# A change to a kernel

A Trainium2 kernel in raw Bass. Each change is traced through the code before it is run; then its result is given, and at the end why.

## The inputs

The reference program's inputs, by name, type and shape:

~~~text
x: float32 [8, 512, 256]
ctx_1024: float32 [8, 512, 256]
L0_attn_Wq: float32 [256, 256]
L0_attn_bq: float32 [256]
L0_attn_Wk: float32 [256, 256]
L0_attn_bk: float32 [256]
L0_attn_Wv: float32 [256, 256]
L0_attn_bv: float32 [256]
L0_attn_Wp: float32 [256, 256]
L0_attn_bp: float32 [256]
L0_xattn_W_Q: float32 [16, 256, 64]
L0_xattn_W_K: float32 [16, 256, 64]
L0_xattn_W_V: float32 [16, 256, 64]
L0_xattn_W_O: float32 [16, 64, 256]
L0_xattn_b_Q: float32 [16, 64]
L0_xattn_b_K: float32 [16, 64]
L0_xattn_b_V: float32 [16, 64]
L0_xattn_b_O: float32 [256]
L0_ffn_Wg: float32 [8, 256]
L0_ffn_W1: float32 [8, 512, 256]
L0_ffn_b1: float32 [8, 512]
L0_ffn_W2: float32 [8, 512, 256]
L0_ffn_b2: float32 [8, 512]
L0_ffn_W3: float32 [8, 256, 512]
L0_ffn_b3: float32 [8, 256]
~~~

## The kernel

This version passes the check below. Parts that the changes do not touch are left out, as marked.

~~~python
from contextlib import ExitStack
import numpy as np
import concourse.bass as bass
from concourse import mybir
F32 = mybir.dt.float32
F32R = mybir.dt.float32r
BF16 = mybir.dt.bfloat16
FP8 = mybir.dt.float8e4
U32 = mybir.dt.uint32
I32 = mybir.dt.int32
ALU = mybir.AluOpType
ACT = mybir.ActivationFunctionType
AX_X = mybir.AxisListType.X
P = 128
NB, SEQ, DIM = 8, 512, 256
TOK = NB * SEQ
TT = SEQ // P
DC = DIM // P
LIN_D = 16
HEADS, HD = 16, 64
PAIRS = HEADS // 2
INNER = HEADS * HD
UNITS = HEADS * TT
ORDER = (3, 0, 2, 1)
NE, FF, TOPK = 8, 512, 2
# ... lines 26 to 33 stand in the diff
DEPTH = 4
LOOK = 6
BUFS = 8
EPS = 1e-5
# ... lines 38 to 44 stand in the diff
    t = np.zeros((P, C_COLS), np.float32)
    t[:, C_IDENT:C_IDENT + P] = r == c
    t[:, C_TRI:C_TRI + P] = r < c
# ... lines 48 to 57 stand in the diff
    t[:, C_LANE + 6] = -0.5
    t[:, C_LANE + 7] = -0.5
    return t
def unit(u):
    return u // (2 * TT), ORDER[u // 2 % TT], u % 2
def at(i, per, k):
# ... lines 64 to 70 stand in the diff
class Round:
    def __init__(self, i, base, norms, own=True, tail=True, ahead=True):
        self.i, self.base = i, base
        self.own, self.tail, self.ahead = own, tail, ahead
        self.tail_norm, self.ahead_norm = norms, norms + (1 if tail else 0)
        self.table = sorted(TABLE_OWN * own + TABLE_TAIL * tail + TABLE_NEXT * ahead)
    def number(self, job, k=0):
        return self.base + [(j, n) for _, j, n in self.table if j not in "KQ"].index((job, k))
    def slot(self, u):
        return [(job, k) for s, job, k in self.table if s == u]
def in_bank7(table):
    return sum(job not in "KQ" for _, job, _ in table)
PER_ROUND = in_bank7(TABLE_OWN + TABLE_TAIL + TABLE_NEXT)
# ... lines 84 to 89 left out
    return Round(0, in_bank7(TABLE_NEXT), 1, tail=False)
# ... lines 91 to 94 left out
def epilogue():
    return Round(NB, NB * PER_ROUND - in_bank7(TABLE_TAIL), 2 * NB - 1, own=False, ahead=False)
PRODUCTS = NB * PER_ROUND
# ... lines 98 to 103 stand in the diff
            return ctx.enter_context(nc.sbuf_tensor(name, shape, dt))
        def sem(name):
            return ctx.enter_context(nc.semaphore(name))
        PS = ctx.enter_context(nc.psum_tensor("PS", [P, 8, 512], F32))
        cst = sb("cst", [P, C_COLS])
        ident = cst[:, C_IDENT:C_IDENT + P]
# ... lines 110 to 117 stand in the diff
        wOH, wOL = (w3L[:, 8 * SEQ + n * PAIRS * DIM:8 * SEQ + (n + 1) * PAIRS * DIM].rearrange("p (a b) -> p a b", b=DIM)
                    for n in range(2))
        hTH, hTL = (sb(name, [P, FF], F32R) for name in ("hTH", "hTL"))
        ARENA = 32 * 1024
        arena = sb("arena", [P, ARENA])
        used = [0, 0]
        def view(stage, *shape, dt=F32):
            n = int(np.prod(shape)) * (4 if dt in (F32, U32, I32) else 2 if dt == BF16 else 1) // 4
            a = used[stage]
            used[stage] += n
            assert used[stage] <= ARENA, used
            v = arena[:, a:a + n]
            if dt != F32:
                v = v.bitcast(dt)
            if len(shape) > 1:
                names = "abc"[:len(shape)]
                v = v.rearrange(f"p ({' '.join(names)}) -> p {' '.join(names)}",
                                **dict(zip(names[1:], shape[1:])))
            return v
# ... lines 137 to 163 left out
        PT = [view(0, TT, SEQ) for _ in range(4)]
        wO_raw = PT[0].rearrange("p a b -> p (a b)").rearrange("p (a b) -> p a b", b=DIM)
        stage_w = [prob[:, n * BUFS // 2:(n + 1) * BUFS // 2].rearrange("p a b -> p (a b)") for n in range(2)]
        w1_sb, w2_sb = view(1, NE * DC * FF), view(1, NE * DC * FF)
        w3_raw = w1_sb
# ... lines 169 to 197 stand in the diff
        xgT = view(1, 2, DIM)
        g_s, v_s = view(1, 2, FF), view(1, 2, FF)
        silu_s, h_s = view(1, 2, FF), view(1, 2, FF)
        yo = view(1, 2, DIM)
        used[1] = 0
# ... lines 203 to 205 left out
        s_const, s_wq, s_wlin, s_wo = sem("const_in"), sem("wq_in"), sem("lin_weights_in"), sem("wo_in")
        s_wraw = [sem(f"raw_weights_in{q}") for q in range(4)]
        s_w3, s_w12 = sem("w3_in"), sem("w12_in")
        s_wOH, s_wOL, r_w3h, r_w3l = sem("wO_rounded"), sem("wO_rest"), sem("w3_rounded"), sem("w3_rest")
        s_cb, s_wexp, s_wmag, s_wadd, s_wcvt = sem("consts_bf16"), sem("w_exponents"), sem("w_magic"), sem("w_added"), sem("w_rounded")
        s_nbQ, s_wscaled = sem("scaled_bQ"), sem("scaled_WQ")
        s_xT, s_xr, s_cT, s_x2out = sem("xT_in"), sem("x_rows_in"), sem("ctx_in"), sem("x2_out")
        p7, x7 = sem("bank7_mm"), sem("bank7_read")
        d_z = sem("Z_rest")
        p_kq, a_h, d_l = sem("KQ_mm"), sem("KQ_rounded"), sem("KQ_rest")
        p_s, p_t, p_z = sem("score_mm"), sem("probT_mm"), sem("z_mm")
        a_k, a_e, a_t = sem("k_exp_relu"), sem("exp_done"), sem("probT0_sb")
        d_kf, d_qf, d_ce, d_cm = sem("k_feat"), sem("q_feat"), sem("ctx_exponents"), sem("ctx_magic")
# ... lines 219 to 227 stand in the diff
        m_xt, m_xs, m_g, m_v, m_ht, m_o = sem("xgT_mm"), sem("xgT_sb"), sem("g_mm"), sem("v_mm"), sem("hT_mm"), sem("o_mm")
        m_hl, m_gb, m_vb, m_si_, m_h, m_hs, m_yo = sem("hT_rest"), sem("g_bias"), sem("v_bias"), sem("silu"), sem("h_sb"), sem("hT_sb"), sem("yo_sb")
        c_mix, c_sum, c_pre, c_st, c_mv, c_ve, c_rs, c_o = sem("mix_half"), sem("mix_plus_x2"), sem("mix_pre"), sem("mix_stats"), sem("mix_mv"), sem("mix_ve"), sem("mix_rstd"), sem("mix_out")
        s_passed = sem("waits_passed")
# ... lines 232 to 240 left out
        ds = bass.ds
# ... lines 242 to 244 left out
        def _(sp):
# ... lines 246 to 267 left out
            sp.dma_start(bQ_c, bQ.rearrange("(c p) -> p c", p=P), allow_slow_non_contiguous=True).then_inc(s_wo, 16)
# ... lines 269 to 274 stand in the diff
            sp.wait_ge(g_cq, 1)
# ... lines 276 to 286 left out
            sp.wait_ge(x7, last_round().number("V", PAIRS - 1) + 1)
# ... lines 288 to 299 left out
            sp.wait_ge(x7, PRODUCTS)
# ... lines 301 to 304 left out
            sp.dma_start(b3_b, b3.partition_broadcast(P)).then_inc(s_w12, 16)
# ... lines 306 to 311 stand in the diff
                a, n, h = i * GT * P, GT * P, i % DEPTH
                sp.dma_start(yy[:, h], y_d[a * TOPK:(a + n) * TOPK, :]
                             .rearrange("(a p j) d -> p a (j d)", p=P, j=TOPK)).then_inc(c_in[h], 16)
# ... lines 315 to 326 left out
        def _(pe):
            mm = nc.tensor.matmul
            B6, B7 = PS[:, 6, :], PS[:, 7, :]
# ... lines 330 to 341 left out
            def vTk(r):
# ... lines 343 to 390 left out
            def x2T(r, k):
                pe.wait_ge(d_x2, at(r.i, TT, 0))
                for t in range(TT):
                    last = nc.tensor.transpose(B7[:, t * P:(t + 1) * P], x1_s[:, t, k * P:(k + 1) * P], ident)
                return last
            def gate(r):
                for t in range(TT):
                    for k in range(DC):
# ... lines 399 to 404 stand in the diff
                    wait_past(pe, d_l, r.i, 2 * PAIRS, kq_events(job, k) - 1)
                    (proj_k if job == "K" else proj_q)(r, k).then_inc(p_kq, 1)
                    return
                if r.tail or r.number(job, k) > 0:
                    pe.wait_ge(x7, r.number(job, k))
                if job == "V":
                    last = proj_v(r, k)
                elif job == "wo":
                    last = out_rows(r, k)
                elif job == "x2T":
# ... lines 415 to 420 stand in the diff
                    last = kv_rows(r, k)
                elif job == "vTk":
                    last = vTk(r)
                elif job == "vTkWp":
# ... lines 425 to 430 left out
            def scores(r, u):
                p, t, _ = unit(u)
# ... lines 433 to 487 left out
            for u in range(0, LOOK, 2):
                scores(prologue(), UNITS + u)
# ... lines 490 to 492 left out
            run(last_round())
# ... lines 494 to 510 stand in the diff
                pe.wait_ge(m_in[h], at(nth, 16, 16))
                for k in range(DC):
                    last = nc.tensor.transpose(PS[:, 0, k * P:(k + 1) * P], xg[:, h, k * P:(k + 1) * P], ident)
# ... lines 514 to 530 left out
            def down(e, s, nth, h, bank_read, value):
                pe.wait_ge(bank_read, value)
                pe.wait_ge(m_hl, at(s, 1, 1))
                wH, wL = (w[:, ds(e * (FC * DIM), FC * DIM)] for w in (w3H, w3L))
                for f in range(FC):
                    for n, (h_part, w_part) in enumerate(((hTH, wH), (hTH, wL), (hTL, wH))):
# ... lines 537 to 543 stand in the diff
            up_g(e, *tile(0, 0))
# ... lines 545 to 547 left out
            with pe.Fori(0, (MOE_TILES - 1) // 2) as u:
# ... lines 549 to 560 left out
        def _(act):
            A = nc.scalar.activation
            B6, B7 = PS[:, 6, :], PS[:, 7, :]
# ... lines 564 to 633 left out
            act.wait_ge(p7, epilogue().number("wo", TT - 1) + 1)
            def round_w3(e):
                part = slice(e * FC * DIM, (e + 1) * FC * DIM)
                A(w3H[:, part], w3_raw[:, part], ACT.Copy).then_inc(r_w3h, 1)
            for e in range(NE // 2):
                round_w3(e)
            for _, job, k in epilogue().table:
                read(epilogue(), job, k)
                if (job, k) == ("x2T", 0):
# ... lines 643 to 656 stand in the diff
            def hidden(s, nth, h):
                act.wait_ge(m_ht, at(s, 1, 1))
                A(hTH[:, :], PS[:, 5, :], ACT.Copy).then_inc(m_hs, 1)
            silu(*tile(0, 0))
            with act.Fori(0, (MOE_TILES - 1) // 2) as u:
# ... lines 662 to 665 left out
            for i in range(GROUPS):
# ... lines 667 to 669 left out
                for t in range(GT):
                    A(zz[:, i % DEPTH, t, :], yy[:, i % DEPTH, t, 0:DIM], ACT.Copy,
                      scale=gates[:, 0, i * GT + t:i * GT + t + 1]).then_inc(c_mix, 1)
        @block.vector
        def _(ve):
            V = nc.vector
            def row_stats(t, pre, st, pre_done, value, done_st):
                ve.wait_ge(pre_done, value)
                V.bn_stats(st[:, t, 0:6], pre[:, t, :]).then_inc(done_st, 1)
            def mean_var(t, st, mvt, done_st, value, done_mv):
                wait_alone(ve, done_st, value)
# ... lines 681 to 687 stand in the diff
                    ve.wait_ge(a_h, at(r.i, 2 * PAIRS, kq_events(job, k)))
                    V.scalar_tensor_tensor(low[:, k % 2, :], B6, bias[:, k:k + 1], high[:, k % 2, :].bitcast(F32),
                                           ALU.add, ALU.subtract).then_inc(d_l, 1)
                    return
                if job == "wo":
# ... lines 693 to 695 left out
                ve.wait_ge(p7, r.number(job, k) + 1)
                if job == "V":
                    V.tensor_tensor(V_s[:, k % 2], B7.rearrange("p (a b) -> p a b", b=P),
                                    bV_b[:, k * P:(k + 1) * P].unsqueeze(1).to_broadcast([P, TT, P]), ALU.add).then_inc(x7, 1)
# ... lines 700 to 707 stand in the diff
                    V.tensor_tensor(bd_s, B7[:, 0:DIM].rearrange("p (a b) -> p a b", b=P),
                                    cst[:, C_BLOCK:C_BLOCK + P].unsqueeze(1).to_broadcast([P, DC, P]), ALU.mult).then_inc(x7, 1)
                else:
                    V.tensor_tensor(xr_s[:, 2 * k:2 * k + 2, :], B7.rearrange("p (a b) -> p a b", b=DIM),
                                    xr_s[:, 2 * k:2 * k + 2, :], ALU.add).then_inc(x7, 1)
            def q_feature(r, m):
                ve.wait_ge(x7, r.number("q", m) + 1)
                V.scalar_tensor_tensor(q_s[:, m, :], q_s[:, m, :], 1.0, rq_s, ALU.min, ALU.add).then_inc(d_qf, 1)
            def k_feature(r, t):
                ve.wait_ge(a_k, at(r.i, TT, TT + t + 1))
                V.scalar_tensor_tensor(kv_s[:, t, 0:DIM], ek_s, 1.0, rk_s, ALU.min, ALU.add).then_inc(d_kf, 1)
# ... lines 719 to 752 left out
            def row_min(r, u):
                n = (unit(u)[1] + 1) * P
                ve.wait_ge(p_s, at(r.i, UNITS, u + 1))
                b = u % BUFS
                wait_past(ve, p_t, r.i, UNITS, u - BUFS + 1)
                V.tensor_tensor_reduce(prob[:, b, 0:n], PS[:, u % 4, 0:n], cst[:, C_MASK + SEQ - n:C_MASK + SEQ], 1.0, 3.0 * FAR,
                                       ALU.add, ALU.min, smin[:, b:b + 1]).then_inc(d_min, 1)
            def row_inv(r, u):
                ve.wait_ge(a_e, at(r.i, UNITS, u + 1))
                V.reciprocal(sinv[:, u % BUFS:u % BUFS + 1], ssum[:, u % BUFS:u % BUFS + 1]).then_inc(d_inv, 1)
# ... lines 763 to 768 stand in the diff
                    if u + LOOK - 2 < UNITS or r.ahead:
                        row_inv(r, u + LOOK - 2)
                    for job, k in r.slot(u - 1):
                        if job not in ("K", "Q"):
# ... lines 773 to 777 left out
                    if e == 1:
                        ve.wait_ge(p_t, at(r.i, UNITS, u + 1))
                        V.tensor_copy(PT[2 * (p % 2) + 1][:, 0:t + 1, t * P:(t + 1) * P],
                                      PS[:, 5, 0:(t + 1) * P].rearrange("p (a b) -> p a b", b=P)).then_inc(d_t, 1)
# ... lines 782 to 792 left out
                    for job, k in r.slot(u - 3):
                        if job == "kv":
                            k_feature(r, k)
                    if r.tail and u == 11:
# ... lines 797 to 802 stand in the diff
                        lin_mean_var(r)
                    if r.ahead and u in (45, 46):
                        x1q_rows(r, u - 45)
                    if u in (22, 23):
# ... lines 807 to 812 stand in the diff
            def round_weights(n):
                _, wt, k, c = raw_w[n]
# ... lines 815 to 817 left out
                V.tensor_scalar(magic[:, m:m + 512].bitcast(U32), raw_bits[:, q:q + 512].bitcast(U32), 0x7F800000, None,
                                ALU.bitwise_and).then_inc(s_wexp, 1)
# ... lines 820 to 823 left out
                V.tensor_tensor(magic[:, m:m + 512], raw_bits[:, q:q + 512], magic[:, m + 512:m + 1024], ALU.add).then_inc(s_wadd, 1)
# ... lines 825 to 831 left out
            for n, (_, job, k) in enumerate(r.table):
# ... lines 833 to 854 left out
                if n + 1 == 2 * N_WRAW // 3:
                    ve.wait_ge(s_wcvt, n + 1)
                    V.tensor_scalar(wQ, wQ, -1.0 / HD ** 0.5, None, ALU.mult).then_inc(s_wscaled, 1)
            for u in range(LOOK):
                row_min(r, UNITS + u)
            for u in range(LOOK - 2):
                row_inv(r, UNITS + u)
            run(first_round())
# ... lines 863 to 880 stand in the diff
                V.tensor_tensor(w3L[:, part], w3_raw[:, part], w3H[:, part].bitcast(F32), ALU.subtract).then_inc(r_w3l, 1)
            r = epilogue()
            z_rest(r, -1)
            for _, job, k in r.table:
                if job == "gate":
# ... lines 886 to 921 stand in the diff
            while d < NE:
                V.tensor_copy(cb[:, 0:d], ca[:, 0:d])
# ... lines 924 to 974 stand in the diff
                ve.wait_ge(m_xt, at(s, 1, 1))
                V.tensor_copy(xgT[:, h, :], PS[:, 0, 0:DIM]).then_inc(m_xs, 1)
            def gate_bias(s, nth, h):
                e = expert_of(s)
                ve.wait_ge(m_g, at(s, 1, 1))
                V.tensor_tensor(g_s[:, h, :], PS[:, 1 + h, :], b1_b[:, ds(e * FF, FF)], ALU.add).then_inc(m_gb, 1)
            def hidden_rest(s, nth, h):
                ve.wait_ge(m_hs, at(s, 1, 1))
                V.tensor_tensor(hTL[:, :], PS[:, 5, :], hTH[:, :].bitcast(F32), ALU.subtract).then_inc(m_hl, 1)
# ... lines 984 to 1038 left out
        def _(po):
            G = nc.gpsimd
# ... lines 1041 to 1061 left out
            def context_subtract(r, n):
                if n == 0:
                    po.wait_ge(g_ca, at(r.i, 1, 2))
                    if r.own:
                        po.wait_ge(p7, r.number("V", PAIRS - 1) + 1)
                signal(G.tensor_tensor(quarter(cq_s, n), quarter(cT_s, n), quarter(qm_s, n), ALU.subtract), n, g_cq)
            def x1_plus_bias(r, n):
                if n == 0:
                    if not r.tail:
                        po.wait_ge(s_wo, 16 * 6)
                    po.wait_ge(d_x1, at(r.i, TT, TT))
                signal(G.tensor_tensor(x1_s[:, n, :], x1_s[:, n, :], bO_b, ALU.add), n, g_res2)
            def lin_rstd(r):
                wait_alone(po, d_mv, at(r.ahead_norm, TT, TT))
                rsqrt(rstd1, mv1, g_ve, at(r.ahead_norm, 1, 1), g_rs)
# ... lines 1077 to 1082 stand in the diff
                    wait_alone(po, d_inv, at(r.i, UNITS, u + 1))
                    b = u % BUFS
                    G.tensor_scalar(prob[:, b, 0:n], prob[:, b, 0:n], sinv[:, b:b + 1], 1.0, ALU.mult, ALU.mult).then_inc(g_n, 1)
                    if r.tail and u == 14:
# ... lines 1087 to 1090 left out
                        x_plus_bias(r, u - 36)
                    if r.ahead and u in range(40, 44):
# ... lines 1093 to 1098 stand in the diff
            for n in range(TT):
                x_plus_bias(prologue(), n)
# ... lines 1101 to 1105 left out
            run(first_round())
            for i in range(1, NB - 1):
# ... lines 1108 to 1122 stand in the diff
                wait_alone(po, m_yo, at(s, 1, 1))
                G.indirect_dma_start(out=y_d, out_offset=bass.IndirectOffsetOnAxis(ap=s_idx[:, h:h + 1], axis=0),
# ... lines 1125 to 1138 stand in the diff
            gather(*tile(0, 1))
            transposed(*tile(0, 0))
            gather(*tile(0, 2))
            for k in (1, 2):
                transposed(*tile(0, k))
                gather(*tile(0, k + 2))
                scatter(*tile(0, k - 1), first=k == 1, second=k == 2)
            with po.Fori(1, (MOE_TILES - 1) // 2) as u:
                for k in (1, 2):
                    transposed(*tile(u, k))
# ... lines 1149 to 1156 stand in the diff
            add_x2(0)
            add_x2(1)
            for i in range(GROUPS):
                if i + 2 < GROUPS:
                    add_x2(i + 2)
                po.wait_ge(c_mv, GT * (i + 1))
# ... lines 1163 to 1165 left out
def kernel(x, ctx_1024, L0_attn_Wq, L0_attn_bq, L0_attn_Wk, L0_attn_bk, L0_attn_Wv, L0_attn_bv, L0_attn_Wp, L0_attn_bp,
# ... lines 1167 to 1172 left out
    def cols(w):
# ... lines 1174 to 1190 left out
~~~

## The check

Each version is built for the chip and then run in the instruction-level simulator with its race detector on. The run must end, and the outputs must be finite and agree with the reference within bounds. A version can fail by a data race, a semaphore race, a deadlock, NaN or inf, wrong values, a read of memory that it has not written, or a refusal by the build. The simulator fills memory that was never written with NaN and refuses most reads of bytes that still belong to an earlier tile.

## Change 1, to the kernel above

~~~diff
--- before.py
+++ after.py
@@ -26,8 +26,11 @@
 FC = FF // P
 ROWTILES = TOK // P
 MOE_TILES = TOK * TOPK // P + NE - 1
-LIST_COLS = MOE_TILES + 2
-HOT = 8
+TILE_COLS = MOE_TILES + 2
+PAGES = TOK // P
+LIST_COLS = NE * PAGES + 1
+LIST_ROW = 512
+LIST_BITS = 9
 DUMP = TOK * TOPK
 GT = 2
 GROUPS = ROWTILES // GT
@@ -38,7 +41,8 @@
 FAR = 1e30
 C_IDENT, C_TRI, C_BLOCK, C_IOTA, C_LANE = 0, P, 2 * P, 3 * P, 4 * P
 C_CODE = C_LANE + 8
-C_MASK = C_CODE + ROWTILES
+C_BASE = C_CODE + ROWTILES * TOPK
+C_MASK = C_BASE + NE
 C_COLS = C_MASK + SEQ
 def constants():
     r, c = np.arange(P)[:, None], np.arange(P)[None, :]
@@ -48,10 +52,10 @@
     t[:, C_BLOCK:C_BLOCK + P] = r // LIN_D == c // LIN_D
     t[:, C_IOTA:C_IOTA + P] = c
     t[:, C_LANE] = np.arange(P)
-    t[:, C_LANE + 1] = DUMP + 1 + np.arange(P)
-    t[:, C_LANE + 2] = 2 * np.arange(P) + 1
-    t[:, C_LANE + 3] = 2 * np.arange(P) + 2
-    t[:, C_CODE:C_CODE + ROWTILES] = np.arange(ROWTILES)
+    t[:, C_LANE + 1] = DUMP + np.arange(P)
+    n = np.arange(ROWTILES * TOPK)[None, :]
+    t[:, C_CODE:C_CODE + ROWTILES * TOPK] = TOPK * (n // (TT * TOPK) * SEQ + n % TT * P + r) + n // TT % TOPK
+    t[:, C_BASE:C_BASE + NE] = np.arange(NE) * TOK
     t[:, C_MASK + SEQ - P:C_MASK + SEQ] = np.where(c > r, FAR, 0.0)
     t[:, C_LANE + 4] = -0.5
     t[:, C_LANE + 5] = -0.5
@@ -64,7 +68,7 @@
     return i * per + k
 TABLE_OWN = ([(2 * TT * p + 1, "V", p + 1) for p in range(PAIRS - 1)]
              + [(2 * TT * p + n, job, p + 2) for p in range(PAIRS - 2) for n, job in ((3, "K"), (6, "Q"))])
-TABLE_TAIL = [(3, "wo", 0), (4, "wo", 1), (6, "wo", 2), (8, "wo", 3), (15, "x2T", 0), (18, "x2T", 1), (21, "gate", 0)]
+TABLE_TAIL = [(3, "wo", 0), (4, "wo", 1), (6, "wo", 2), (8, "wo", 3), (15, "x2T", 0), (18, "x2T", 1), (21, "gate", 0), (34, "pre", 0)]
 TABLE_NEXT = [(12, "kv", 0), (13, "kv", 1), (19, "kv", 2), (20, "kv", 3), (23, "q", 0), (26, "q", 1), (28, "vTk", 0),
               (31, "vTkWp", 0), (38, "y", 0), (39, "y", 1), (51, "x1T", 0), (53, "x1T", 1),
               (52, "K", 0), (54, "Q", 0), (57, "V", 0), (59, "K", 1), (62, "Q", 1)]
@@ -98,6 +102,7 @@
 def decoder_kernel(nc, x, xT, cT, Wq, Wk, Wv, Wp, bq, bk, bv, bp, WQ, WK, WV, WO, bQ, bK, bV, bO,
                    WgT, W1T, b1, W2T, b2, W3T, b3, consts, out):
     x2_d = nc.dram_tensor("x2_rows", (TOK, DIM), F32, kind="Internal").ap()
+    list_d = nc.dram_tensor("slot_lists", (P * LIST_ROW, 1), U32, kind="Internal").ap()
     y_d = nc.dram_tensor("expert_rows", (DUMP + P, DIM), F32, kind="Internal").ap()
     with ExitStack() as ctx:
         def sb(name, shape, dt=F32):
@@ -110,8 +115,16 @@
         ident_b = sb("ident_b", [P, P], BF16)
         tri_b = sb("tri_b", [P, P], BF16)
         ones_b = sb("ones_b", [P, P], BF16)
-        logits = sb("logits", [P, ROWTILES, NE])
-        gates = sb("gates", [P, TOPK, ROWTILES])
+        logits, top, topi = sb("logits", [P, TT, NE]), sb("top", [P, TT, NE]), sb("topi", [P, TT, NE], U32)
+        gap, gates = sb("gap", [P, ROWTILES]), sb("gates", [P, TOPK, ROWTILES])
+        choice, hot = sb("choice", [P, TOPK, TT]), sb("hot", [P, TOPK, TT, NE])
+        both_b, pre = sb("both_b", [P, TT * NE], BF16), sb("pre", [P, 2, TT, NE])
+        running, before = sb("running", [P, TT + 1, NE]), sb("before", [P, TT, NE])
+        place, place_i = sb("place", [P, TOPK * TT]), sb("place_i", [P, TOPK * TT], I32)
+        lane_i, entry = sb("lane_i", [P, TOPK * TT], I32), sb("entry", [P, 2, TOPK * TT], U32)
+        code_u = sb("code_u", [P, ROWTILES * TOPK], U32)
+        lists, gather_l = sb("lists", [P, LIST_COLS], U32), sb("gather_l", [P, LIST_COLS], U32)
+        expert, column = sb("expert", [P, TILE_COLS], I32), sb("column", [P, TILE_COLS], I32)
         w3H, w3L = (sb(name, [P, NE * FC * DIM], F32R) for name in ("w3H", "w3L"))
         ZH, ZL = (w3H[:, n * PAIRS * SEQ:(n + 1) * PAIRS * SEQ].rearrange("p (a b) -> p a b", b=SEQ) for n in range(2))
         QH, QL, KH, KL = (w3L[:, n * 2 * SEQ:(n + 1) * 2 * SEQ].rearrange("p (a b) -> p a b", b=SEQ) for n in range(4))
@@ -169,29 +182,11 @@
         W2_EARLY = (EARLY - NE * DC * FF) // (DC * FF)
         b1_b, b2_b, b3_b = view(1, NE * FF), view(1, NE * FF), view(1, NE * DIM)
         mark = used[1]
-        top = view(1, ROWTILES, NE)
-        topi = view(1, ROWTILES, NE, dt=U32)
-        choice = view(1, TOPK, ROWTILES)
-        lane_hot = view(1, 2, HOT, P, dt=BF16)
-        used[1] -= 2 * HOT * P // 2
-        onehot = view(1, TOPK, ROWTILES * NE)
-        run_a, run_b = view(1, ROWTILES, NE), view(1, ROWTILES, NE)
-        both_b = view(1, ROWTILES * NE, dt=BF16)
-        before = view(1, ROWTILES, NE)
         etiles, etiles_i = view(1, NE), view(1, NE, dt=I32)
-        cum_a, cum_b = view(1, NE), view(1, NE)
-        slot = view(1, TOPK, ROWTILES)
-        slot_i, tile_i, lane_i = (view(1, TOPK * ROWTILES, dt=I32) for _ in range(3))
-        tile_f, lane_f = view(1, TOPK * ROWTILES), view(1, TOPK * ROWTILES)
-        past = view(1, LIST_COLS, NE)
-        used[1] -= LIST_COLS * NE
-        tile_hot, code_hot = view(1, 2, HOT, LIST_COLS), view(1, 2, HOT, 2 * LIST_COLS, dt=BF16)
-        hi_s, code, empty = view(1, LIST_COLS), view(1, LIST_COLS), view(1, LIST_COLS)
-        expert_f = view(1, LIST_COLS)
-        expert = sb("expert", [P, LIST_COLS], I32)
-        gather_l = sb("gather_l", [P, LIST_COLS], U32)
-        scatter_l = sb("scatter_l", [P, LIST_COLS], U32)
-        code_i = view(1, LIST_COLS, dt=I32)
+        cum_a, cum_b, spare = view(1, NE), view(1, NE), view(1, NE)
+        past, skipped = view(1, TILE_COLS, NE), view(1, TILE_COLS, NE)
+        expert_f, column_f = view(1, TILE_COLS), view(1, TILE_COLS)
+        gate_a, gate_b = view(1, ROWTILES), view(1, ROWTILES)
         used[1] = mark
         xg = view(1, 2, DIM)
         g_idx, s_idx = sb("g_idx", [P, 2], U32), sb("s_idx", [P, 2], U32)
@@ -219,9 +214,9 @@
         d_st, d_mv, d_x1, d_xq, d_x2 = sem("ln_stats"), sem("ln_mean_var"), sem("x1_rows"), sem("x1q_rows"), sem("x2_rows_sb")
         d_min, d_inv, d_t, a_z = sem("row_min"), sem("row_inv"), sem("probT1_sb"), sem("Z_rounded")
         g_ca, g_cq, g_res, g_ve, g_rs, g_n, g_res2 = sem("ctx_added"), sem("ctx_rounded"), sem("x_plus_bias"), sem("var_eps"), sem("rstd"), sem("prob_normed"), sem("x1_plus_bias")
-        r_d, r_e, r_pre, r_hot, r_list, r_tab = sem("route_dve"), sem("route_exp"), sem("prefix_mm"), sem("hot_ready"), sem("list_mm"), sem("tables_ready")
-        r_gap = sem("logit_gap")
-        r_lane, r_tile, r_low, r_high = sem("lane_hot"), sem("tile_hot"), sem("code_low"), sem("code_high")
+        r_d, r_e, r_hot, r_tab = sem("route_dve"), sem("route_exp"), sem("hot_ready"), sem("tables_ready")
+        r_gap, r_entry, r_map = sem("logit_gap"), sem("entries_ready"), sem("tile_map_ready")
+        s_empty, s_list, s_lists = sem("lists_empty"), sem("entries_out"), sem("lists_in")
         m_gi, m_si = sem("gather_idx"), sem("scatter_idx")
         m_in, m_out = [sem(f"tokens_in{h}") for h in range(2)], [sem(f"rows_out{h}") for h in range(2)]
         c_in, s_out = [sem(f"mix_in{h}") for h in range(DEPTH)], [sem(f"out_stored{h}") for h in range(2)]
@@ -269,6 +264,8 @@
             sp.dma_start(bK_c, bK.rearrange("(c p) -> p c", p=P), allow_slow_non_contiguous=True).then_inc(s_wo, 16)
             sp.dma_start(bV_b, bV.partition_broadcast(P)).then_inc(s_wo, 16)
             sp.dma_start(bO_b, bO.partition_broadcast(P)).then_inc(s_wo, 16)
+            sp.wait_ge(r_entry, 1)
+            sp.dma_start(list_d.rearrange("(p c) o -> p (c o)", c=LIST_ROW)[:, 0:LIST_COLS], lists[:, :]).then_inc(s_empty, 16)
             def store_x2(i):
                 sp.wait_ge(d_x2, at(i, TT, TT))
                 sp.dma_start(x2_d[ds(i * SEQ, SEQ), :].rearrange("(a p) d -> p a d", p=P), x1_s).then_inc(s_x2out, 16)
@@ -306,6 +303,8 @@
             for q in range(1, 4):
                 sp.wait_ge(r_w3l, (q + 1) * NE // 4)
                 load_w1(q * NE // 4, (q + 1) * NE // 4)
+            sp.wait_ge(s_list, 16 * ROWTILES * TOPK)
+            sp.dma_start(lists[:, :], list_d.rearrange("(p c) o -> p (c o)", c=LIST_ROW)[:, 0:LIST_COLS]).then_inc(s_lists, 16)
             sp.wait_ge(m_out[0], 16 * ((MOE_TILES + 1) // 2))
             sp.wait_ge(m_out[1], 16 * (MOE_TILES // 2))
             def load_mix(i):
@@ -399,6 +398,10 @@
                         last = mm(B7[:, t * NE:(t + 1) * NE], x2T_s[:, k, t * P:(t + 1) * P], wg[:, k, :],
                                   start=k == 0, stop=k == DC - 1)
                 return last
+            def prefix(r):
+                pe.wait_ge(r_hot, at(r.i, 1, 0))
+                mm(B7[:, 0:TT * NE], tri_b[:, :], both_b[:, :], start=True, stop=True)
+                return mm(B7[:, TT * NE:2 * TT * NE], ones_b[:, :], both_b[:, :], start=True, stop=True)
             def product(r, job, k):
                 if job in ("K", "Q"):
                     wait_past(pe, d_z, r.i, PAIRS, k - 2 + (PAIRS if k < 2 else 0))
@@ -415,6 +418,8 @@
                     last = x2T(r, k)
                 elif job == "gate":
                     last = gate(r)
+                elif job == "pre":
+                    last = prefix(r)
                 elif job == "q":
                     last = q_features(r, k)
                 elif job == "kv":
@@ -494,17 +499,6 @@
             weighted(epilogue(), -1)
             for _, job, k in epilogue().table:
                 product(epilogue(), job, k)
-            pe.wait_ge(r_hot, 1)
-            mm(PS[:, 0, 0:ROWTILES * NE], tri_b[:, :], both_b, start=True, stop=True)
-            mm(PS[:, 1, 0:ROWTILES * NE], ones_b[:, :], both_b, start=True, stop=True).then_inc(r_pre, 1)
-            for c in range(ROWTILES * TOPK // HOT):
-                pe.wait_ge(r_lane, c + 1)
-                pe.wait_ge(r_low, c + 1)
-                pe.wait_ge(r_high, c + 1)
-                for m in range(HOT):
-                    last = mm(PS[:, 2, 0:2 * LIST_COLS], lane_hot[:, c % 2, m, :], code_hot[:, c % 2, m, :],
-                              start=c == 0 and m == 0, stop=(c + 1) * HOT + m == ROWTILES * TOPK + HOT - 1)
-                last.then_inc(r_list, 1)
             def expert_of(s):
                 return pe.value_load(expert[0:1, ds(s, 1)], min_val=0, max_val=NE - 1)
             def tokensT(s, nth, h):
@@ -537,7 +531,7 @@
                         last = mm(PS[:, 6, 0:DIM], h_part[:, f * P:(f + 1) * P], w_part[:, f * DIM:(f + 1) * DIM],
                                   start=f == 0 and n == 0, stop=f == FC - 1 and n == 2)
                 last.then_inc(m_o, 1)
-            pe.wait_ge(r_tab, 1)
+            pe.wait_ge(r_map, 1)
             pe.wait_ge(s_w12, 16 * 9)
             tokensT(*tile(0, 0))
             e = expert_of(0)
@@ -643,14 +637,8 @@
                     round_w3(NE // 2)
             for e in range(NE // 2 + 1, NE):
                 round_w3(e)
-            for c in range(ROWTILES * TOPK // HOT):
-                low = C_LANE + 2 + c * HOT // ROWTILES
-                if c >= 2:
-                    act.wait_ge(r_list, c - 1)
-                act.wait_ge(r_tile, c + 1)
-                A(code_hot[:, c % 2, :, 0:LIST_COLS], tile_hot[:, c % 2], ACT.Copy, scale=cst[:, low:low + 1]).then_inc(r_low, 1)
             act.wait_ge(r_gap, 1)
-            A(gates[:, 1, :], choice[:, 0, :], ACT.Exp).then_inc(r_e, 1)
+            A(gates[:, 1, :], gap[:, :], ACT.Exp).then_inc(r_e, 1)
             def silu(s, nth, h):
                 act.wait_ge(m_gb, at(s, 1, 1))
                 A(silu_s[:, h, :], g_s[:, h, :], ACT.Silu).then_inc(m_si_, 1)
@@ -681,7 +669,7 @@
                 V.bn_aggr(mvt[:, t, :], st[:, t, 0:6]).then_inc(done_mv, 1)
             B6, B7 = PS[:, 6, :], PS[:, 7, :]
             def read(r, job, k):
-                if job not in ("K", "Q", "V", "wo", "gate", "kv", "vTk", "y"):
+                if job not in ("K", "Q", "V", "wo", "gate", "pre", "kv", "vTk", "y"):
                     return
                 if job in ("K", "Q"):
                     high, low, bias = (KH, KL, bK_c) if job == "K" else (QH, QL, nbQ)
@@ -700,8 +688,9 @@
                 elif job == "wo":
                     V.tensor_tensor(x1_s[:, k, :], B7[:, 0:DIM], x1_s[:, k, :], ALU.add).then_inc(x7, 1)
                 elif job == "gate":
-                    V.tensor_copy(logits[:, ds(r.i * TT - TT, TT), :], B7[:, 0:TT * NE].rearrange("p (a b) -> p a b", b=NE))\
-                     .then_inc(x7, 1)
+                    V.tensor_copy(logits[:, :, :], B7[:, 0:TT * NE].rearrange("p (a b) -> p a b", b=NE)).then_inc(x7, 1)
+                elif job == "pre":
+                    V.tensor_copy(pre[:, :, :, :], B7[:, 0:2 * TT * NE].rearrange("p (n a b) -> p n a b", n=2, b=NE)).then_inc(x7, 1)
                 elif job == "kv":
                     V.tensor_tensor(kv_s[:, k, :], B7, bkv_b, ALU.add).then_inc(x7, 1)
                 elif job == "vTk":
@@ -763,6 +752,47 @@
             def z_rest(r, p):
                 ve.wait_ge(a_z, at(r.i, PAIRS, p + 1))
                 V.tensor_tensor(ZL[:, p % PAIRS, :], B6, ZH[:, p % PAIRS, :].bitcast(F32), ALU.subtract).then_inc(d_z, 1)
+            step = [0]
+            def done(ins):
+                ins.then_inc(r_d, 1)
+                step[0] += 1
+                ve.wait_ge(r_d, step[0])
+            def best_two(r):
+                ve.wait_ge(x7, r.number("gate") + 1)
+                for t in range(TT):
+                    last = V.max(top[:, t, :], logits[:, t, :])
+                done(last)
+                for t in range(TT):
+                    last = V.max_index(topi[:, t, :], top[:, t, :], logits[:, t, :])
+                done(last)
+                first = (r.i - 1) * TT
+                V.tensor_tensor(gap[:, first:first + TT], top[:, :, 1], top[:, :, 0], ALU.subtract)
+                done(V.tensor_copy(choice[:, :, :], topi[:, :, 0:TOPK].rearrange("p t j -> p j t")))
+                iota_e = cst[:, C_IOTA:C_IOTA + NE].unsqueeze(1).to_broadcast([P, TT, NE])
+                for j in range(TOPK):
+                    last = V.tensor_tensor(hot[:, j], iota_e, choice[:, j, :].unsqueeze(2).to_broadcast([P, TT, NE]), ALU.is_equal)
+                done(last)
+                V.tensor_tensor(both_b[:, :], hot[:, 0].rearrange("p t e -> p (t e)"), hot[:, 1].rearrange("p t e -> p (t e)"),
+                                ALU.add).then_inc(r_hot, 1)
+            def places(r):
+                ve.wait_ge(x7, r.number("pre") + 1)
+                if r.i == 1:
+                    V.tensor_copy(running[:, 0, :], cst[:, C_BASE:C_BASE + NE])
+                else:
+                    done(V.tensor_copy(running[:, 0, :], running[:, TT, :]))
+                done(V.tensor_copy(running[:, 1:TT + 1, :], pre[:, 1]))
+                for t in range(TT):
+                    done(V.tensor_tensor(running[:, t + 1, :], running[:, t, :], running[:, t + 1, :], ALU.add))
+                done(V.tensor_tensor(before[:, :, :], running[:, 0:TT, :], pre[:, 0], ALU.add))
+                done(V.tensor_tensor(hot[:, :, :, :], hot[:, :, :, :], before[:, :, :].unsqueeze(1).to_broadcast([P, TOPK, TT, NE]),
+                                     ALU.mult))
+                done(V.tensor_reduce(place[:, :], hot[:, :, :, :].rearrange("p j t e -> p (j t) e"), AX_X, ALU.add))
+                done(V.tensor_copy(place_i[:, :], place[:, :]))
+                done(V.tensor_scalar(lane_i[:, :], place_i[:, :], P - 1, LIST_BITS, ALU.bitwise_and, ALU.logical_shift_left))
+                done(V.tensor_scalar(place_i[:, :], place_i[:, :], 7, None, ALU.logical_shift_right))
+                if r.i > 2:
+                    ve.wait_ge(s_list, 16 * (r.i - 2) * TOPK * TT)
+                V.tensor_tensor(entry[:, r.i % 2, :].bitcast(I32), place_i[:, :], lane_i[:, :], ALU.bitwise_or).then_inc(r_entry, 1)
             def run(r):
                 for u in range(UNITS):
                     p, t, e = unit(u)
@@ -797,6 +827,10 @@
                         out_mean_var(r)
                     if r.tail and u in (13, 14):
                         x2_rows(r, u - 13)
+                    if r.tail and u == 27:
+                        best_two(r)
+                    if r.tail and u == 37:
+                        places(r)
                     if r.ahead and u == 33:
                         context_magic(r)
                     if r.ahead and u == 42:
@@ -807,6 +841,8 @@
                         x1_rows(r, u - 22)
             ve.wait_ge(s_const, 16)
             V.tensor_copy(ident_b[:, :], ident).then_inc(s_cb, 1)
+            V.tensor_copy(code_u[:, :], cst[:, C_CODE:C_CODE + ROWTILES * TOPK])
+            V.tensor_copy(lists[:, :], cst[:, C_LANE + 1:C_LANE + 2].to_broadcast([P, LIST_COLS])).then_inc(r_entry, 1)
             V.memset(ones_b[:, :], 1.0).then_inc(s_cb, 1)
             V.tensor_copy(tri_b[:, :], cst[:, C_TRI:C_TRI + P]).then_inc(s_cb, 1)
             raw_bits, magic = stage_w[0], stage_w[1]
@@ -863,18 +899,6 @@
             for i in range(1, NB - 1):
                 run(middle_round(i))
             run(last_round())
-            step = [0]
-            def done(ins):
-                ins.then_inc(r_d, 1)
-                step[0] += 1
-                ve.wait_ge(r_d, step[0])
-            def best_two(a, b):
-                for t in range(a, b):
-                    last = V.max(top[:, t, :], logits[:, t, :])
-                done(last)
-                for t in range(a, b):
-                    last = V.max_index(topi[:, t, :], top[:, t, :], logits[:, t, :])
-                done(last)
             def w3_rest(e):
                 part = slice(e * FC * DIM, (e + 1) * FC * DIM)
                 ve.wait_ge(r_w3h, e + 1)
@@ -886,36 +910,23 @@
                     for e in range(NE):
                         w3_rest(e)
                 read(r, job, k)
+                if job == "gate":
+                    best_two(r)
+                    V.tensor_copy(gap[:, ROWTILES - TT:], gap[:, ROWTILES - TT:]).then_inc(r_gap, 1)
+                if job == "pre":
+                    places(r)
                 if job == "wo":
                     out_stats(r, k)
-                    if k < TT - 1:
-                        n = (ROWTILES - TT) // (TT - 1) + 1
-                        best_two(k * n, min((k + 1) * n, ROWTILES - TT))
                     if k == TT - 1:
                         out_mean_var(r)
                         x2_rows(r, 0)
                         x2_rows(r, 1)
-            ve.wait_ge(x7, PRODUCTS)
-            best_two(ROWTILES - TT, ROWTILES)
-            done(V.tensor_copy(choice, topi[:, :, 0:TOPK].rearrange("p t j -> p j t")))
-            iota_e = cst[:, C_IOTA:C_IOTA + NE].unsqueeze(1).to_broadcast([P, ROWTILES, NE])
-            hot = [onehot[:, j, :].rearrange("p (t e) -> p t e", e=NE) for j in range(TOPK)]
-            for j in range(TOPK):
-                done(V.tensor_tensor(hot[j], iota_e, choice[:, j, :].unsqueeze(2).to_broadcast([P, ROWTILES, NE]), ALU.is_equal))
-            V.tensor_tensor(both_b, onehot[:, 0, :], onehot[:, 1, :], ALU.add).then_inc(r_hot, 1)
-            ve.wait_ge(r_pre, 1)
-            done(V.tensor_copy(run_a, PS[:, 1, 0:ROWTILES * NE].rearrange("p (t e) -> p t e", e=NE)))
-            a, b = run_a, run_b
-            d = 1
-            while d < ROWTILES:
-                V.tensor_copy(b[:, 0:d, :], a[:, 0:d, :])
-                done(V.tensor_tensor(b[:, d:, :], a[:, d:, :], a[:, 0:ROWTILES - d, :], ALU.add))
-                a, b = b, a
-                d *= 2
-            done(V.tensor_scalar(etiles, a[:, ROWTILES - 1, :], float(P - 1), None, ALU.add))
+            done(V.tensor_tensor(cum_a, running[:, TT, :], cst[:, C_BASE:C_BASE + NE], ALU.subtract))
+            done(V.tensor_scalar(etiles, cum_a, float(P - 1), None, ALU.add))
             done(V.tensor_copy(etiles_i, etiles))
             done(V.tensor_scalar(etiles_i, etiles_i, 7, None, ALU.logical_shift_right))
             done(V.tensor_copy(etiles, etiles_i))
+            V.tensor_scalar(spare, etiles, -1.0, float(PAGES), ALU.mult, ALU.add)
             done(V.tensor_copy(cum_a, etiles))
             ca, cb = cum_a, cum_b
             d = 1
@@ -924,51 +935,24 @@
                 done(V.tensor_tensor(cb[:, d:], ca[:, d:], ca[:, 0:NE - d], ALU.add))
                 ca, cb = cb, ca
                 d *= 2
-            done(V.tensor_tensor(past, cst[:, C_IOTA:C_IOTA + LIST_COLS].unsqueeze(2).to_broadcast([P, LIST_COLS, NE]),
-                                 ca.unsqueeze(1).to_broadcast([P, LIST_COLS, NE]), ALU.is_ge))
+            iota_s = cst[:, C_IOTA:C_IOTA + TILE_COLS]
+            done(V.tensor_tensor(past, iota_s.unsqueeze(2).to_broadcast([P, TILE_COLS, NE]),
+                                 ca.unsqueeze(1).to_broadcast([P, TILE_COLS, NE]), ALU.is_ge))
+            V.tensor_tensor(skipped, past, spare.unsqueeze(1).to_broadcast([P, TILE_COLS, NE]), ALU.mult)
             done(V.tensor_reduce(expert_f, past, AX_X, ALU.add))
-            done(V.tensor_scalar(expert_f, expert_f, float(NE - 1), None, ALU.min))
-            done(V.tensor_copy(expert[:, :], expert_f))
-            done(V.tensor_tensor(cb, ca, etiles, ALU.subtract))
-            done(V.tensor_scalar(cb, cb, float(P), None, ALU.mult))
-            done(V.tensor_tensor(before, a, PS[:, 1, 0:ROWTILES * NE].rearrange("p (t e) -> p t e", e=NE), ALU.subtract))
-            done(V.tensor_tensor(before, before, PS[:, 0, 0:ROWTILES * NE].rearrange("p (t e) -> p t e", e=NE), ALU.add))
-            done(V.tensor_tensor(before, before, cb.unsqueeze(1).to_broadcast([P, ROWTILES, NE]), ALU.add))
-            for j in range(TOPK):
-                done(V.tensor_tensor(hot[j], hot[j], before, ALU.mult))
-                done(V.tensor_reduce(slot[:, j, :], hot[j], AX_X, ALU.add))
-            flat = slot.rearrange("p j t -> p (j t)")
-            done(V.tensor_copy(slot_i, flat))
-            done(V.tensor_scalar(tile_i, slot_i, 7, None, ALU.logical_shift_right))
-            done(V.tensor_scalar(lane_i, slot_i, P - 1, None, ALU.bitwise_and))
-            done(V.tensor_copy(tile_f, tile_i))
-            done(V.tensor_copy(lane_f, lane_i))
-            for c in range(ROWTILES * TOPK // HOT):
-                cols = slice(c * HOT, (c + 1) * HOT)
-                if c >= 2:
-                    ve.wait_ge(r_list, c - 1)
-                V.tensor_tensor(tile_hot[:, c % 2], cst[:, C_IOTA:C_IOTA + LIST_COLS].unsqueeze(1).to_broadcast([P, HOT, LIST_COLS]),
-                                tile_f[:, cols].unsqueeze(2).to_broadcast([P, HOT, LIST_COLS]), ALU.is_equal).then_inc(r_tile, 1)
-                V.tensor_tensor(lane_hot[:, c % 2], cst[:, C_IOTA:C_IOTA + P].unsqueeze(1).to_broadcast([P, HOT, P]),
-                                lane_f[:, cols].unsqueeze(2).to_broadcast([P, HOT, P]), ALU.is_equal).then_inc(r_lane, 1)
-            V.tensor_tensor(choice[:, 0, :], top[:, :, 1], top[:, :, 0], ALU.subtract).then_inc(r_gap, 1)
+            done(V.tensor_reduce(column_f, skipped, AX_X, ALU.add))
+            done(V.tensor_tensor(column_f, column_f, iota_s, ALU.add))
+            V.tensor_scalar(expert[:, :], expert_f, float(NE - 1), None, ALU.min)
+            V.tensor_scalar(column[:, :], column_f, float(LIST_COLS - 1), None, ALU.min).then_inc(r_map, 1)
+            ve.wait_ge(s_lists, 16)
+            V.tensor_scalar(gather_l[:, :], lists[:, :], DUMP - 1, 1, ALU.bitwise_and, ALU.logical_shift_right).then_inc(r_tab, 1)
             ve.wait_ge(r_e, 1)
-            done(V.tensor_scalar(gates[:, 0, :], gates[:, 1, :], 1.0, None, ALU.add))
-            done(V.reciprocal(slot[:, 0, :], gates[:, 0, :]))
-            done(V.tensor_copy(gates[:, 0, :], slot[:, 0, :]))
-            done(V.tensor_tensor(slot[:, 1, :], gates[:, 1, :], slot[:, 0, :], ALU.mult))
-            done(V.tensor_copy(gates[:, 1, :], slot[:, 1, :]))
-            ve.wait_ge(r_list, ROWTILES * TOPK // HOT)
-            done(V.tensor_copy(hi_s, PS[:, 2, LIST_COLS:2 * LIST_COLS]))
-            done(V.scalar_tensor_tensor(code, hi_s, float(TOPK * P), PS[:, 2, 0:LIST_COLS], ALU.mult, ALU.add))
-            done(V.tensor_scalar(empty, code, 0.0, cst[:, C_LANE + 1:C_LANE + 2], ALU.is_equal, ALU.mult))
-            done(V.tensor_scalar(hi_s, code, -1.0, 0.0, ALU.add, ALU.max))
-            done(V.tensor_tensor(empty, empty, code, ALU.add))
-            done(V.tensor_scalar(empty, empty, -1.0, None, ALU.add))
-            done(V.tensor_copy(scatter_l[:, :], empty))
-            done(V.tensor_copy(code_i, hi_s))
-            done(V.tensor_scalar(gather_l[:, :].bitcast(I32), code_i, 1, None, ALU.logical_shift_right))
-            V.tensor_copy(hi_s, expert_f).then_inc(r_tab, 1)
+            done(V.tensor_scalar(gate_a, gates[:, 1, :], 1.0, None, ALU.add))
+            done(V.reciprocal(gate_b, gate_a))
+            V.tensor_copy(gates[:, 0, :], gate_b)
+            done(V.tensor_tensor(gate_a, gates[:, 1, :], gate_b, ALU.mult))
+            V.tensor_copy(gates[:, 1, :], gate_a)
+            ve.wait_ge(r_map, 1)
             def expert_of(s):
                 return ve.value_load(expert[0:1, ds(s, 1)], min_val=0, max_val=NE - 1)
             def tokensT(s, nth, h):
@@ -1077,6 +1061,13 @@
             def out_rstd(r):
                 wait_alone(po, d_mv, at(r.tail_norm, TT, TT))
                 rsqrt(rstd, mv, g_ve, at(r.tail_norm, 1, 1), g_rs)
+            def list_entry(r, c):
+                if c == 0:
+                    po.wait_ge(r_entry, r.i + 1)
+                    po.wait_ge(s_empty, 16)
+                col = (r.i - 1) * TT * TOPK + c
+                G.indirect_dma_start(out=list_d, out_offset=bass.IndirectOffsetOnAxis(ap=entry[:, r.i % 2, c:c + 1], axis=0),
+                                     in_=code_u[:, col:col + 1], in_offset=None).then_inc(s_list, 16)
             def run(r):
                 for u in range(UNITS):
                     n = (unit(u)[1] + 1) * P
@@ -1093,6 +1084,8 @@
                         context_add(r, u - 40)
                     if r.ahead and u == 45:
                         lin_rstd(r)
+                    if r.tail and u >= UNITS - TOPK * TT:
+                        list_entry(r, u - UNITS + TOPK * TT)
                     if r.ahead and u in (52, 53):
                         context_subtract(r, 2 * u - 104)
                         context_subtract(r, 2 * u - 103)
@@ -1108,15 +1101,19 @@
                 run(middle_round(i))
             run(last_round())
             out_rstd(epilogue())
+            for c in range(TOPK * TT):
+                list_entry(epilogue(), c)
+            def column_of(s):
+                return po.value_load(column[0:1, ds(s, 1)], min_val=0, max_val=LIST_COLS - 1)
             def gather(s, nth, h):
-                G.tensor_copy(g_idx[:, h:h + 1], gather_l[:, ds(s, 1)]).then_inc(m_gi, 1)
+                G.tensor_copy(g_idx[:, h:h + 1], gather_l[:, ds(column_of(s), 1)]).then_inc(m_gi, 1)
                 wait_alone(po, m_gi, at(s, 1, 1))
                 G.indirect_dma_start(out=xg[:, h, :], out_offset=None, in_=x2_d,
                                      in_offset=bass.IndirectOffsetOnAxis(ap=g_idx[:, h:h + 1], axis=0)).then_inc(m_in[h], 16)
             def scatter(s, nth, h, first=False, second=False):
                 if not (first or second):
                     po.wait_ge(m_out[h], nth * 16)
-                G.tensor_copy(s_idx[:, h:h + 1], scatter_l[:, ds(s, 1)]).then_inc(m_si, 1)
+                G.tensor_copy(s_idx[:, h:h + 1], lists[:, ds(column_of(s), 1)]).then_inc(m_si, 1)
                 po.wait_ge(m_si, at(s, 1, 1))
                 if not first:
                     po.wait_ge(m_out[1 - h], (nth + h) * 16)
@@ -1125,14 +1122,7 @@
                                      in_=yo[:, h, :], in_offset=None).then_inc(m_out[h], 16)
             def transposed(s, nth, h):
                 po.wait_ge(m_xt, at(s, 1, 1))
-            for c in range(ROWTILES * TOPK // HOT):
-                first = C_CODE + c * HOT % ROWTILES
-                if c >= 2:
-                    po.wait_ge(r_list, c - 1)
-                po.wait_ge(r_tile, c + 1)
-                G.tensor_tensor(code_hot[:, c % 2, :, LIST_COLS:], tile_hot[:, c % 2],
-                                cst[:, first:first + HOT].unsqueeze(2).to_broadcast([P, HOT, LIST_COLS]),
-                                ALU.mult).then_inc(r_high, 1)
+            po.wait_ge(r_map, 1)
             po.wait_ge(r_tab, 1)
             po.wait_ge(s_x2out, 16 * NB)
             gather(*tile(0, 0))
@@ -1149,8 +1139,8 @@
                     gather(*tile(u, k + 2))
                     scatter(*tile(u, k - 1))
             scatter(*tile(0, MOE_TILES - 1))
-            po.wait_ge(m_in[0], 16 * ((LIST_COLS + 1) // 2))
-            po.wait_ge(m_in[1], 16 * (LIST_COLS // 2))
+            po.wait_ge(m_in[0], 16 * ((TILE_COLS + 1) // 2))
+            po.wait_ge(m_in[1], 16 * (TILE_COLS // 2))
             def add_x2(i):
                 po.wait_ge(c_mix, GT * (i + 1))
                 G.tensor_tensor(zz[:, i % DEPTH], zz[:, i % DEPTH], xx[:, i % DEPTH], ALU.add).then_inc(c_sum, 1)
~~~

### Trace

1. The hunks in order, without judgement.
 - Constants: `TILE_COLS` is 73, `PAGES` 32, `LIST_COLS` 257, `LIST_ROW` 512. `C_CODE` widens to 64 columns, and `C_BASE` is new.
 - `TABLE_TAIL` gains `(34, "pre", 0)`. DRAM gains `list_d` with 65,536 one-word rows.
 - New small SBUF tensors include `entry` (two halves by round parity), `lists`, `code_u` and `running`. The arena's routing views shrink.
 - Semaphores: `r_entry, r_map, s_empty, s_list, s_lists` are added; `r_pre`, `r_list`, `r_lane` and similar go.
 - SP writes empty lists out after `r_entry`, and reads them back after `s_list` reaches `16 * 64`.
 - PE gains `prefix` in bank 7 and loses the list matmuls. ScalarE loses the code copies.
 - VectorE gains `best_two(r)` and `places(r)` per round, and a tile map at the end.
 - GpSimd gains `list_entry`: eight indirect scatters per round, each `.then_inc(s_list, 16)`. `gather` and `scatter` index through `column`.

2. Does the list arithmetic address the right words? `place` is `expert * 4096 + rank`. For expert 7, rank 4095 it is 32767: lane 127, page 255. The entry is `127 << 9 | 255` = 65279, below 65536. For expert 0, rank 0 it is 0. For expert 3, rank 130 the place is 12418: lane 2, page 97, so the entry is 1121. Page 256 stays empty, as `LIST_COLS - 1` needs. All values are below 2^24, so fp32 holds them exactly.

3. Does `code_u` match `entry`? Column c is j*4+t. In round 1, c=5 gives n=5: `TOPK * (0 + 128 + r) + 1`, which is token 128+r, choice 1. In the epilogue, c=7 gives n=63: token 7*512+3*128+r, choice 1. An empty word is `DUMP + p`; masked with 8191 and shifted it gives row p//2, which is valid. As a scatter index it stays within `DUMP + P` rows.

4. Tile map: `column = s + sum of spare` over passed experts. If expert 0 has 9 tiles, s=9 gives 9+23=32, the first page of expert 1. Past the last tile, s=total gives 256; larger s is clamped to 256. The sum holds.

5. Bank 7: gate is product slot 21, read at u=22, and `best_two` runs at u=27. Its `r_hot` increment makes the value r.i. At slot 34 `prefix` waits for r.i: 1 in round 1, 4 in round 4, 8 in the epilogue. VectorE reads `pre` at u=35 and uses it at u=37. Both matmuls use `start=True` on columns 0–31 and 32–63 of one bank. The Trainium skill's PSUM page says `first_mm` clears bits and not data, and nothing accumulates here. `both_b` is rewritten only after `places` has seen `x7` for `pre`. ScalarE's own `read` is left out, so its treatment of `pre` cannot be judged here.

6. Dependent VectorE steps: `running[:, 0]`, the row loop, `before`, `hot`, `place`, `place_i` and `lane_i` each end in `done(...)`, which increments `r_d` and waits. `gap` is written just before a `done`, so its later self-copy is covered. In `best_two` the value that `both_b` reads is also behind a `done`.

7. Do the temporary arena views collide with the expert loop? From `mark`, `etiles` through `spare` take words 0–40, `past` and `skipped` reach 1208, the two maps reach 1354, and the gates reach 1418. `xg` is 0–512, `xgT` 512–1024, `g_s` 1024–2048. GpSimd gathers into `xg` after `r_map` and `r_tab`, when `past` has been reduced. `gate_a` and `gate_b` lie in `g_s`, which VectorE writes later, behind its wait for `m_g`. Nothing overlaps live.

8. `lists` and `list_d`: VectorE fills `lists`, then `r_entry` becomes 1; SP stores it and signals `s_empty`; GpSimd waits `s_empty` 16 before each round's first scatter. SP reloads after `s_list` = 16*64 = 1024, the full total of 8 rounds of 8. VectorE waits `s_lists` 16, then raises `r_tab`, which GpSimd awaits before reading `lists`. Closed. Two scatters share no list word, because every place is unique.

9. `entry` reuse. Writer: `V.tensor_tensor(entry[:, r.i % 2, :]...)`. Reader: the scatter DMAs of round r.i−2. Guard: `if r.i > 2: ve.wait_ge(s_list, 16 * (r.i - 2) * TOPK * TT)`.
 - Round 1: no wait; `r_entry` becomes 2, and GpSimd at u=56..63 issues eight scatters, up to 128 in total.
 - Round 2: no wait; `r_entry` becomes 3. GpSimd waits `r_entry` 3 and `s_empty` 16, both unrelated to round 1's completions. It issues eight more, up to 256.
 - Round 3: VectorE at u=37 waits `s_list` ≥ 128 before overwriting half 1, which round 1's DMAs read.

10. Which increments can make 128? Does any line hold round 2's scatters until round 1's have completed? `list_entry` waits on neither `s_list` nor a second semaphore, and VectorE's guard starts only at r.i=3. Issue order on the GpSimd queue does not close it: the DMA page of the Trainium skill says completion is not ordered between DMAs, and that two in flight on one semaphore can fill each other's count. So seven of round 1 plus parts of round 2 can meet 128. At the epilogue, the wait for 768 can likewise be met with round 7's increments, since up to 896 may be outstanding.

11. Does other code supply the order indirectly? Round 2's `places` needs `x7` and `r_d` only. No printed line waits on `s_list` apart from this guard and SP's final 1024. The rest of the kernel splits in-flight streams instead: `m_in[h]`, `m_out[h]`, `c_in[h]` have one semaphore per slot, and `gather` k+2 follows `transposed` k, so one transfer per `m_in[h]` is outstanding. `s_list` has up to sixteen. The elapsed time of a round makes a bad value unlikely but does not order it.

12. Weighing. Addressing, bank use, arena reuse and the final list load close. The partial wait on `s_list` remains: different increments can meet it, from round 3 on, on every schedule in the sense of missing order. The stale overwrite of `entry` is the consequence, a data race behind that same wait. Wrong values are unlikely given the timing. The forecast is a semaphore race on `s_list`. The remaining doubt is whether the detector takes DMAs of one queue as ordered.

Verdict before the run: it fails with a semaphore race (chance of passing: 29 in 100).

### Result

The version failed with a semaphore race.

~~~text
SemaphoreRace: DVE (I-12911) waits for semaphore $165 entries_out >= 128, which can be met by Pool (I-16657) (incremented it to 16), Pool (I-16663) (incremented it to 32), Pool (I-16669) (incremented it to 48), Pool (I-16675) (incremented it to 64), Pool (I-16681) (incremented it to 80), Pool (I-16687) (incremented it to 96), Pool (I-16693) (incremented it to 112), Pool (I-16699) (incremented it to 128) and also by Pool (I-16908) (incremented it to 144), Pool (I-16914) (incremented it to 160), Pool (I-16920) (incremented it to 176), Pool (I-16926) (incremented it to 192), Pool (I-16932) (incremented it to 208), Pool (I-16938) (incremented it to 224), Pool (I-16944) (incremented it to 240), Pool (I-16950) (incremented it to 256): on hardware the wait may pass after either.
~~~

## Trying a fix

Step 10 found this: the guard of `places` in round 3 wants 128 on `entries_out`, round 1's eight scatters, but round 2's eight, the message's 144 to 256, are ordered after neither. A wait in `list_entry` for all earlier rounds supplies that order for every guard.

~~~diff
--- before.py
+++ after.py
@@ -1066,4 +1066,6 @@
                     po.wait_ge(r_entry, r.i + 1)
                     po.wait_ge(s_empty, 16)
+                    if r.i > 1:
+                        po.wait_ge(s_list, 16 * (r.i - 1) * TOPK * TT)
                 col = (r.i - 1) * TT * TOPK + c
                 G.indirect_dma_start(out=list_d, out_offset=bass.IndirectOffsetOnAxis(ap=entry[:, r.i % 2, c:c + 1], axis=0),
~~~

Round r's scatters now follow all `128 * (r - 1)` earlier increments, so those that a guard in `places` does not count come after those it counts. The new wait counts every scatter issued so far and depends on no later work, so it adds no deadlock; SP's final 1024 stays. No space or semaphore is added. What remains is a hidden fault, such as how ScalarE's left-out `read` treats `pre`, or how the detector judges scatters into `list_d`. Chance of passing: 82 in 100.

The patched version passed the check.

The run confirms that ordering each round's scatters behind the earlier rounds' ends the race; the patched version was not run on a chip. The check found no other fault. The patch cures the fault at every guard and keeps the change whole. It gives up the overlap of one round's scatters with the previous round's, and GpSimd work queued behind the new wait is held too.

## Why change 1 failed

The deciding rule is in the message and in the Trainium skill's DMA page: two DMAs in flight sharing a semaphore can fill each other's count. Before the change `s_list` and its waits did not exist. The double-buffered `lane_hot` and `code_hot` were guarded by `r_list`, which only matmuls raised, one per chunk and in program order.

Chip harm is unclear, not run: the count can lie there, but this guard protects only reads of `entry`, and no printed line shows when an indirect DMA reads its offsets.

The trace in hindsight. The forecast was right. Steps 9 and 10 decided it.

Step 6 is false in part: "`running[:, 0]`... each end in `done(...)`". In round 1 the copy `V.tensor_copy(running[:, 0, :], cst[:, C_BASE:C_BASE + NE])` has no `done`; the next copy has one.

Step 10 is false in "up to 896 may be outstanding". Rounds 1 to 7 add 896 in total, and round 7's guard has already asked for 640, so at most 256 of it is still to come when the epilogue's guard waits. That the wait for 768 can be met with round 7's increments holds.

Step 12 calls the overwrite of `entry` "a data race behind that same wait"; the message reports only the wait.

Step 11's "The rest of the kernel splits in-flight streams instead" is too wide: the printed loads that raise `s_wo` are issued one after another with no wait between them. Step 5 left ScalarE's `read` open; the patched version does not touch it and passed, so no fault shows there.

The result settles step 12's doubt: the detector does not take these DMAs, issued by Pool on one semaphore, as ordered.

To carry over. When a change adds a wait for a partial count on a semaphore raised by several DMAs, check whether each increment that the wait does not count is ordered after the wait, or after the increments that it counts; if one is ordered after neither, the count does not identify which transfers have finished.
